# A change to a kernel

A Trainium2 kernel in raw Bass. Each change is traced through the code before it is run; then its result is given, and at the end why.

## The inputs

From the reference program:

~~~python
kernel_name = 'mk_hybrid_d1_jaxref_r8_5093e1'
~~~

The reference program's inputs, by name, type and shape:

~~~text
L0_attn_a_x: float32 [8, 256, 128]
L0_attn_a_Win: float32 [128, 512]
L0_attn_a_bin: float32 [512]
L0_attn_a_Wx: float32 [256, 40]
L0_attn_a_bx: float32 [40]
L0_attn_a_Wdt: float32 [8, 256]
L0_attn_a_bdt: float32 [256]
L0_attn_a_A_log: float32 [256, 16]
L0_attn_a_Dp: float32 [256]
L0_attn_a_Wout: float32 [256, 128]
L0_attn_a_bout: float32 [128]
L0_attn_b_ternary_factor_u: float32 [1024, 128]
L0_attn_b_ternary_factor_v: float32 [1024, 128]
L0_ffn_Wp1: float32 [128, 128]
L0_ffn_bp1: float32 [128]
L0_ffn_Wp2: float32 [128, 8]
L0_ffn_bp2: float32 [8]
L0_ffn_W1: float32 [8, 128, 256]
L0_ffn_b1: float32 [8, 256]
L0_ffn_W2: float32 [8, 256, 128]
L0_ffn_b2: float32 [8, 128]
L0_ffn_Wo: float32 [128, 128]
L0_ffn_bo: float32 [128]
~~~

## The kernel

This version passes the check below. Parts that the changes do not touch are left out, as marked.

~~~python
from contextlib import ExitStack
import concourse.bass as bass
from concourse import mybir
F32 = mybir.dt.float32
BF16 = mybir.dt.bfloat16
F32R = mybir.dt.float32r
U32 = mybir.dt.uint32
U8 = mybir.dt.uint8
ALU = mybir.AluOpType
ACT = mybir.ActivationFunctionType
AX = mybir.AxisListType.X
P = 128
E_CONST = 2.718281828459045
LOG1P_SPLIT = 2.0 ** -7
def wait(eng, sem, value):
    if not isinstance(value, int) or value > 0:
        eng.wait_ge(sem, value)
class Chain:
    def __init__(self, eng, sem, base):
        self.eng, self.sem, self.count = eng, sem, base
# ... lines 21 to 24 left out
def build(nc, x_in, Win, bin_, Wx, bx, Wdt, bdt, A_log, Dp, Wout, bout, Uf, Vf,
          Wp1, bp1, Wp2, bp2, W1, b1, W2, b2, Wo, bo, out):
    B, S, D = x_in.shape
    DI, NS = A_log.shape
    RK = Wdt.shape[0]
    KD = DI // P
    HB = B // 2
    HT = HB * S
    NBK = HT // 512
# ... lines 34 to 36 left out
    E, _, FH = W1.shape
    SB = S // P
    SCALE = 0.03125
    NIN = 2 * DI // P
    NBC = 2 * NS
    PARTS = 3 * NBC
    ROWS = NIN + 2 * KD + 4
    CB_BIN, CB_DT, CB_DP = 0, NIN, NIN + KD
    CB_BOUT, CB_BO, CB_BP1, CB_BX = ROWS - 4, ROWS - 3, ROWS - 2, ROWS - 1
    assert D == P and S == 256 and NP == 8 and KD == 2 and E == 8 and FH == 2 * P and NBK == 2
    RT_STEPS = 10
    with ExitStack() as ctx:
        def sb(name, shape, dt=F32):
            return ctx.enter_context(nc.sbuf_tensor(name, shape, dt))
        def sem(name):
            return ctx.enter_context(nc.semaphore(name))
        ps = ctx.enter_context(nc.psum_tensor("ps", [P, 8 * 512], F32))
        def bank(i, n=512, at=0):
            return ps[:, 512 * i + at:512 * i + at + n]
        x = sb("x", [P, B * S])
        hT = sb("hT", [P, B * S])
        hs = sb("hs", [P, 2 * HB * P])
        gT = sb("gT", [P, HT])
        ident = sb("ident", [P, P])
# ... lines 61 to 68 stand in the diff
        b12rows = sb("b12rows", [E, 3 * P])
        b12all = sb("b12all", [P, E, 3])
        win = sb("win", [P, 2 * DI])
        wx = sb("wx", [P, KD, PARTS + RK])
        wdt = sb("wdt", [PARTS + RK, DI])
        alog = sb("alog", [P, KD * NS])
        wout = sb("wout", [P, KD, P])
        uvnat = sb("uvnat", [P, 2, NP, P])
# ... lines 77 to 91 stand in the diff
        b12s = sb("b12s", [P, B, 3])
        gf = sb("gf", [P, 2, 2, S])
        rT = sb("rT", [P, 2 * S])
        negA = sb("negA", [P, KD * NS])
        diagD = sb("diagD", [P, KD, P])
        bo3 = sb("bo3", [P, 1])
        with ExitStack() as scan_ctx:
            def early(name, shape, dt=F32):
                return scan_ctx.enter_context(nc.sbuf_tensor(name, shape, dt))
            xs = early("xs", [P, KD, HT])
            zs = early("zs", [P, KD, HT])
            eb = early("eb", [P, KD, HT])
            lnb = early("lnb", [P, KD, HT])
            delta = early("delta", [P, KD, HT])
            u = early("u", [P, KD, HT])
            poly = early("poly", [P, 2, HT])
            small = early("small", [P, HT], U8)
            bcf = early("bcf", [PARTS + RK, HT])
            res = early("res", [PARTS, HT])
            parts = early("parts", [PARTS, HT], BF16)
            mid = early("mid", [PARTS, HT], BF16)
            dA = early("dA", [P, 2, HB, S])
            dBu = early("dBu", [P, 2, HT])
# ... lines 115 to 121 stand in the diff
        v12T_pair = [sb(f"v12T_pair{n}", [P, 2, 2 * S], F32R) for n in range(2)]
        uvT = sb("uvT", [P, 2, 2 * S])
        nat = sb("nat", [P, 2, 4, P])
# ... lines 125 to 128 left out
        ld_rows, ld_mamba, ld_late, ld_nat, ld_scan = (
            sem("ld_rows"), sem("ld_mamba"), sem("ld_late"), sem("ld_nat"), sem("ld_scan"))
        k_pool, k_dve, k_rows, k_cols, k_b12, k_b12c = (
            sem("k_pool"), sem("k_dve"), sem("k_rows"), sem("k_cols"), sem("k_b12"), sem("k_b12c"))
        k_expA, k_nat, k_natlow, k_uvf, k_uvfT, k_split, k_hTlow = (
            sem("k_expA"), sem("k_nat"), sem("k_natlow"), sem("k_uvf"), sem("k_uvfT"), sem("k_split"), sem("k_hTlow"))
        m_poly, m_polypool, m_partspool = sem("m_poly"), sem("m_polypool"), sem("m_partspool")
        fin_g, fin_gT, fin_xp, fin_x = sem("fin_g"), sem("fin_gT"), sem("fin_xp"), sem("fin_x")
# ... lines 137 to 145 stand in the diff
        s_B = [sem(f"s_B{r}") for r in range(2)]
        s_C = [sem(f"s_C{r}") for r in range(2)]
        s_Csb = [sem(f"s_Csb{r}") for r in range(2)]
        s_uB = [[sem(f"s_uB{r}{k}") for k in range(2)] for r in range(2)]
        s_dA = [[sem(f"s_dA{r}{k}") for k in range(2)] for r in range(2)]
        s_scan = [[sem(f"s_scan{r}{k}") for k in range(2)] for r in range(2)]
        s_hC = [[sem(f"s_hC{r}{k}") for k in range(2)] for r in range(2)]
        s_sum = [[sem(f"s_sum{r}{k}") for k in range(2)] for r in range(2)]
# ... lines 154 to 166 left out
        a_qhT = [sem(f"a_qhT{r}") for r in range(2)]
        a_pv = [sem(f"a_pv{r}") for r in range(2)]
        a_v12h = [sem(f"a_v12h{r}") for r in range(2)]
# ... lines 170 to 183 stand in the diff
            return not isinstance(v, int)
        def at(v, scale, n):
            return bass.ds(v * scale, n) if runtime(v) else slice(v * scale, v * scale + n)
        def prev_batch(b):
            return bass.ds(b * S - S, S) if runtime(b) else slice((b - 1) * S, b * S)
# ... lines 189 to 195 left out
        def _(sp):
# ... lines 197 to 201 left out
            for i in range(3):
                sp.dma_start(wx[:, :, i * NBC:(i + 1) * NBC], wx_v[:, :, RK:]).then_inc(ld_mamba, 16)
            sp.dma_start(wx[:, :, PARTS:], wx_v[:, :, 0:RK]).then_inc(ld_mamba, 16)
            sp.dma_start(wdt[PARTS:PARTS + RK, :], Wdt).then_inc(ld_mamba, 16)
# ... lines 206 to 212 stand in the diff
            def load_expert(f, i):
# ... lines 214 to 220 stand in the diff
                    wait(sp, f_h, 2 * j - 1 + s)
                    sp.dma_start(w1s[:, s, :], W1[bass.ds(e, 1), :, :].rearrange("a p n -> p (a n)")).then_inc(w1_ld[s], 16)
                    sp.dma_start(b12s[:, at(2 * i + s, 1, 1), :], b12all[:, bass.ds(e, 1), :]).then_inc(w1_ld[s], 16)
                for s in range(2):
                    wait(sp, f_r, 2 * j - 1 + s)
                    sp.dma_start(w2s[:, s, :, :], W2[bass.ds(chosen[s], 1), :, :].rearrange("a (c p) n -> p (a c) n", p=P))\
                        .then_inc(w2_ld[s], 16)
            sp.wait_ge(k_b12c, 1)
            load_expert(0, 0)
            with sp.Fori(1, 4) as i:
                load_expert(0, i)
# ... lines 232 to 242 stand in the diff
                return pool.tensor_scalar(dst, src, 1.0, 0.0, ALU.mult, ALU.add)
            k = Chain(pool, k_pool, 0)
            k(pool.memset(ident[:], 0.0))
            k(pool.affine_select(out=ident[:], in_=ident[:], compare_op=ALU.not_equal, fill=1.0, base=0,
# ... lines 247 to 255 left out
            def ln_rstd_(c, nb):
                n = SB * nb
                pool.wait_ge(ln_mv, c + 1)
                pool.tensor_tensor(veps[:, 0:n], mv[:, 0:n, 1], eps[:, 0:n], ALU.add).then_inc(ln_eps, 1)
                pool.wait_ge(ln_eps, c + 1)
# ... lines 261 to 268 stand in the diff
            def split_weights():
                pool.wait_ge(ld_nat, 32)
                copy(uvnat_pair[0][:], uvnat[:]).then_inc(k_nat, 1)
                pool.wait_ge(k_nat, 1)
                pool.tensor_tensor(uvnat_pair[1][:], uvnat[:], uvnat_pair[0][:].bitcast(F32), ALU.subtract)\
# ... lines 274 to 281 left out
            def front(g):
                k_ = Chain(pool, m_partspool, 4 * g)
# ... lines 284 to 290 left out
                k_ = Chain(pool, m_polypool, 3 * g)
# ... lines 292 to 298 left out
            def scan_step(J, r):
                for k in range(2):
                    pool.wait_ge(s_scan[r][k], J + 1)
                    if k == 0:
                        pool.wait_ge(s_Csb[r], J + 1)
                    wait(pool, s_sum[1 - r][k], J + r)
                    pool.tensor_tensor(hC[:, k], h[:, k], Csb[:, r], ALU.mult).then_inc(s_hC[r][k], 1)
            for g in range(2):
                J0 = g * NS // 2
# ... lines 308 to 320 stand in the diff
                    split_stream(i - 1)
            split_stream(3)
# ... lines 323 to 329 left out
            def batch(b, first=False, last=False):
                prepare(pool, b)
                for p in range(NP):
# ... lines 333 to 336 left out
                    if not first and p == 5:
                        rt_exp(RT_AT - 1 + b, 1)
            qh_step(0, 0)
            batch(0, first=True)
            with pool.Fori(1, B - 1) as b:
                batch(b)
# ... lines 343 to 348 stand in the diff
            act.dma_start(rows[CB_DT:CB_DT + KD, :], bdt.rearrange("(c p) -> c p", p=P)).then_inc(ld_rows, 16)
            act.dma_start(rows[CB_DP:CB_DP + KD, :], Dp.rearrange("(c p) -> c p", p=P)).then_inc(ld_rows, 16)
            act.dma_start(rows[CB_BOUT:CB_BOUT + 1, :], bout.rearrange("(c p) -> c p", p=P)).then_inc(ld_rows, 16)
# ... lines 352 to 362 left out
            def ln_copy(c, nb, tok, src):
                act.wait_ge(ln_tp, c + 1)
                act.activation(hT[:, tok], src, ACT.Copy).then_inc(ln_hT, 1)
            def fin_copy(f, nb, src, bias, scale):
                wait(act, fin_xp, f)
                act.activation(gT[:, 0:nb * S], src, ACT.Identity, bias=bias, scale=scale).then_inc(fin_gT, 1)
            def rt_gelu(r, nb, src):
                act.wait_ge(rt_r1, r + 1)
                act.activation(g1[:, 0:nb], src, ACT.Gelu, bias=cols[:, CB_BP1:CB_BP1 + 1]).then_inc(rt_g, 1)
# ... lines 372 to 381 left out
            def scan_step(J, r, j, first=False):
                for k in range(2):
                    if first:
                        act.wait_ge(m_u, 2 * g + k + 1)
                    wait(act, s_scan[1 - r][k], J + r)
                    n = k * NS + r + 2 * j
                    act.activation(dA[:, k, :, 1:], delta[:, k].rearrange("p (b s) -> p b s", s=S)[:, :, 1:],
                                   ACT.Exp, scale=negA[:, at(n, 1, 1)]).then_inc(s_dA[r][k], 1)
# ... lines 390 to 427 stand in the diff
                    wait(act, f_r, 2 * j - 1 + s)
                    act.wait_ge(f_h, 2 * j + s + 1)
                    for c in range(2):
                        ins = act.activation(gf[:, s, c], bank(s, S, c * S), ACT.Gelu,
                                             bias=b12s[:, at(2 * i + s, 1, 1), c])
                    ins.then_inc(f_g, 1)
            def ffn_fin(f, fi):
# ... lines 435 to 445 stand in the diff
                    wait(act, a_qh[(p - 1) % 2][i], cnt(act, b, p - 1))
                    act.activation(tau[:, i], bank(i), ACT.Tanh, scale=0.5).then_inc(a_tau[p % 2][i], 1)
            def uvT_step(b, p):
                act.wait_ge(a_uv[p % 2], cnt(act, b, p))
                wait(act, a_nt[p % 2], cnt(act, b, p - 2))
# ... lines 451 to 491 left out
        def _(pe):
            def turn(dst, src, n=P):
                return pe.transpose(dst, src, ident[0:n, 0:n])
            def ln_turn(c, nb, dst):
                pe.wait_ge(ln_h, c + 1)
                for i in range(SB * nb):
                    ins = turn(dst[:, i * P:(i + 1) * P], hs[:, i * P:(i + 1) * P])
                ins.then_inc(ln_tp, 1)
            def fin_turn(f, nb, dst):
                pe.wait_ge(fin_gT, f + 1)
                for i in range(SB * nb):
                    ins = turn(dst[:, i * P:(i + 1) * P], gT[:, i * P:(i + 1) * P])
# ... lines 504 to 516 stand in the diff
            for c in range(3):
                ins = turn(bank(6, E, c * E), b12rows[:, c * P:(c + 1) * P], E)
# ... lines 519 to 522 left out
            def bcast(J, r, j, which):
                if which == 0:
                    wait(pe, s_uB[1 - r][1], J + r)
                else:
                    wait(pe, s_Csb[1 - r], J + r)
                row = which * NS + r + 2 * j
                for nb in range(NBK):
# ... lines 530 to 613 stand in the diff
                    pe.wait_ge(w1_ld[s], 32 * j + 32)
                    wait(pe, f_g, 2 * j - 1 + s)
                    for c in range(2):
                        ins = pe.matmul(bank(s, S, c * S), w1s[:, s, c * P:(c + 1) * P],
                                        hT[:, bass.ds(i * 2 * S + s * S, S) if runtime(i) else slice((2 * i + s) * S, (2 * i + s + 1) * S)],
                                        start=True, stop=True)
                    ins.then_inc(f_h, 1)
            def ffn_second(f, i):
                j = 4 * f + i
                for s in range(2):
                    pe.wait_ge(w2_ld[s], 16 * j + 16)
                    wait(pe, f_rT, 2 * j - 1 + s)
                    pe.wait_ge(f_g, 2 * j + s + 1)
                    for c in range(2):
                        ins = pe.matmul(bank(2 + 3 * s, S), w2s[:, s, c, :], gf[:, s, c], start=(c == 0), stop=(c == 1))
                    ins.then_inc(f_r, 1)
            def ffn_out(f, i):
                pe.wait_ge(f_rT, 2 * (4 * f + i) + 2)
                pe.matmul(bank(3), wo[:], rT[:], start=True, stop=True).then_inc(fin_g, 1)
# ... lines 633 to 643 stand in the diff
                    ins = pe.matmul(dst, stationary[i], moving[j], start=start and n == 0, stop=stop and n == 2)
                return ins
# ... lines 646 to 698 left out
            def batch(b, first=False, last=False):
                prepare(pe, b)
                for p in range(NP):
# ... lines 702 to 720 left out
                    if not first:
                        if p == 1:
                            pe.wait_ge(fin_x, FIN_AT + b)
                        if p == 3:
                            pe.wait_ge(ln_hT, LN_AT + b)
                        if p == 4:
                            pe.wait_ge(rt_g, RT_AT + b)
                        if p == 5:
                            pe.wait_ge(rt_d, RT_AT + b)
# ... lines 730 to 737 stand in the diff
            turn_uv(0, 0)
            pe.wait_ge(ln_hT, LN_F1 + 4)
# ... lines 740 to 761 left out
        def _(dve):
            def ln_stats(c, nb, blk):
                for i in range(SB * nb):
                    ins = dve.bn_stats(stats[:, i, :], x[:, blk(i)])
                ins.then_inc(ln_stat, 1)
                wait(dve, ln_h, c)
                dve.wait_ge(ln_stat, c + 1)
                dve.sem_inc(dve_passed, 1)
                for i in range(SB * nb):
                    ins = dve.bn_aggr(mv[:, i, :], stats[:, i, :])
                ins.then_inc(ln_mv, 1)
            def ln_norm(c, nb, blk, xh=None):
                wait(dve, ln_tp, c)
                dve.wait_ge(ln_rstd, c + 1)
                for i in range(SB * nb):
                    ins = dve.tensor_scalar(hs[:, i * P:(i + 1) * P], x[:, blk(i)], mv[:, i, 0:1], rstd[:, i:i + 1],
                                            ALU.subtract, ALU.mult)
                ins.then_inc(ln_h, 1)
                if xh is not None:
                    dve.wait_ge(ln_h, c + 1)
                    whole = blk(0, SB * nb)
                    dve.tensor_tensor(x[:, whole], x[:, whole], hs[:, 0:SB * nb * P], ALU.add).then_inc(ln_xh, 1)
            def fin_add(f, nb, tok, src):
                dve.wait_ge(fin_xp, f + 1)
                dve.tensor_tensor(x[:, tok], src, x[:, tok], ALU.add).then_inc(fin_x, 1)
                dve.wait_ge(fin_x, f + 1)
# ... lines 788 to 812 stand in the diff
                        return bass.ds(start * P + i * P, n * P)
                    return slice((start + i) * P, (start + i + n) * P)
                return blk
            dve.memset(dA[:, :, :, 0], 0.0).then_inc(k_dve, 1)
# ... lines 817 to 828 left out
            def scan_step(J, r):
                for k in range(2):
                    if k == 0:
                        dve.wait_ge(s_B[r], J + 1)
                    wait(dve, s_scan[1 - r][k], J + r)
                    dve.tensor_tensor(dBu[:, k], ps[:, 0:HT], u[:, k], ALU.mult).then_inc(s_uB[r][k], 1)
                    dve.wait_ge(s_dA[r][k], J + 1)
                    dve.wait_ge(s_uB[r][k], J + 1)
# ... lines 837 to 869 stand in the diff
                with dve.Fori(J0 + 1, J0 + NS // 2) as J:
# ... lines 871 to 886 stand in the diff
                    if s == 0:
                        wait(dve, fin_g, 2 + j)
                    dve.wait_ge(f_r, 2 * j + s + 1)
                    dve.tensor_scalar(rT[:, s * S:(s + 1) * S], bank(2 + 3 * s, S), b12s[:, at(2 * i + s, 1, 1), 2],
# ... lines 891 to 901 stand in the diff
                wait(dve, a_f[p % 2], cnt(dve, b, p - 2))
                dve.wait_ge(a_pr[p % 2], cnt(dve, b, p))
                dve.tensor_scalar(uvT_pair[0][:, p % 2], bank(5), SCALE, None, ALU.mult).then_inc(a_uvh[p % 2], 1)
# ... lines 905 to 972 left out
~~~

## The check

Each version is built for the chip and then run in the instruction-level simulator with its race detector on. The run must end, and the outputs must be finite and agree with the reference within bounds. A version can fail by a data race, a semaphore race, a deadlock, NaN or inf, wrong values, a read of memory that it has not written, or a refusal by the build. The simulator fills memory that was never written with NaN and refuses most reads of bytes that still belong to an earlier tile.

## Change 1, to the kernel above

~~~diff
--- before.py
+++ after.py
@@ -61,8 +61,8 @@
         sel32 = sb("sel32", [PARTS, NBC], BF16)
         sel = sb("sel", [PARTS, NBC, P], BF16)
         neghalf = sb("neghalf", [P, 2 * HB])
-        econst = sb("econst", [1, HB * E])
-        iota8 = sb("iota8", [1, E])
+        econst = sb("econst", [B, E])
+        iota8 = sb("iota8", [B, E])
         eps = sb("eps", [P, 2 * HB])
         rows = sb("rows", [ROWS, P])
         cols = sb("cols", [P, ROWS])
@@ -77,15 +77,15 @@
         uvnat_pair = [sb(f"uvnat_pair{n}", [P, 2, NP, P], F32R) for n in range(2)]
         wp1 = sb("wp1", [P, P])
         wp2 = sb("wp2", [P, E])
-        bp2r = sb("bp2r", [1, E])
+        bp2r = sb("bp2r", [B, E])
         wo = sb("wo", [P, P])
         stats = sb("stats", [P, 2 * HB, 6])
         mv = sb("mv", [P, 2 * HB, 2])
         veps = sb("veps", [P, 2 * HB])
         rstd = sb("rstd", [P, 2 * HB])
-        g1 = sb("g1", [P, HB])
-        rt = sb("rt", [1, 6, HB, E])
-        rs = sb("rs", [1, 6, HB])
+        g1 = sb("g1", [P, B])
+        rt = sb("rt", [B, 6, E])
+        rs = sb("rs", [B, 6])
         idx = sb("idx", [1, 2 * B], U32)
         w1s = sb("w1s", [P, 2, FH])
         w2s = sb("w2s", [P, 2, 2, P])
@@ -115,7 +115,7 @@
             h = early("h", [P, 2, HT])
             hC = early("hC", [P, 2, HT])
             Csb = early("Csb", [P, 2, HT])
-            yT = eb
+            yT = early("yT", [P, KD, HT])
         uvfT = [sb(f"uvfT{n}", [P, 2, CR], F32R) for n in range(2)]
         hT_pair = [sb(f"hT_pair{n}", [P, B * S], F32R) for n in range(2)]
         uvT_pair = [sb(f"uvT_pair{n}", [P, 2, 2 * S], F32R) for n in range(2)]
@@ -137,9 +137,10 @@
         ln_stat, ln_mv, ln_eps, ln_rstd, ln_h, ln_xh, ln_tp, ln_hT = (
             sem("ln_stat"), sem("ln_mv"), sem("ln_eps"), sem("ln_rstd"), sem("ln_h"), sem("ln_xh"),
             sem("ln_tp"), sem("ln_hT"))
-        rt_r1, rt_g, rt_r2, rt_d, rt_pow, rt_idx, rt_chain = (
+        rt_r1, rt_g, rt_r2, rt_d, rt_pow, rt_idx, rt_chain, rt_row = (
             sem("rt_r1"), sem("rt_g"), sem("rt_r2"), sem("rt_d"), sem("rt_pow"), sem("rt_idx"),
-            sem("rt_chain"))
+            sem("rt_chain"), sem("rt_row"))
+        rt_turned = sem("rt_turned")
         m_inp, m_silu, m_xp, m_bcf, m_parts, m_chain, m_dt, m_abs, m_e, m_ln, m_rel, m_u, m_y = (
             sem("m_inp"), sem("m_silu"), sem("m_xp"), sem("m_bcf"), sem("m_parts"), sem("m_chain"),
             sem("m_dt"), sem("m_abs"), sem("m_e"), sem("m_ln"), sem("m_rel"), sem("m_u"), sem("m_y"))
@@ -170,14 +171,14 @@
         a_v12 = [sem(f"a_v12{r}") for r in range(2)]
         a_g = [sem(f"a_g{r}") for r in range(2)]
         pool_passed, dve_passed = sem("pool_passed"), sem("dve_passed")
-        st_out = sem("st_out")
+        st_out, st_last = sem("st_out"), sem("st_last")
         xv = x[:].rearrange("p (b k d) -> p b k d", b=B, k=SB)
         x_dram = x_in.rearrange("b (k p) d -> p b k d", p=P)
         out_dram = out.rearrange("b (k p) d -> p b k d", p=P)
         hTv = hT[:].rearrange("p (b s) -> p b s", s=S)
         LN_A0, LN_A1, LN_F1, LN_AT = 0, 2, 4, 8
         FIN_A, FIN_F1, FIN_AT, FIN_F2 = 0, 2, 6, 14
-        RT_A, RT_AT = 0, 2
+        RT_A, RT_AT = 0, 1
         XH_A, XH_AT = 0, 2
         block = ctx.enter_context(nc.Block())
         def runtime(v):
@@ -206,7 +207,7 @@
             sp.dma_start(wout[:], Wout.rearrange("(k p) n -> p k n", p=P)).then_inc(ld_late, 16)
             sp.dma_start(wp1[:], Wp1).then_inc(ld_late, 16)
             sp.dma_start(wp2[:], Wp2).then_inc(ld_late, 16)
-            sp.dma_start(bp2r[:], bp2.rearrange("(a e) -> a e", a=1)).then_inc(ld_late, 16)
+            sp.dma_start(bp2r[:], bp2.rearrange("(a e) -> a e", a=1).to_broadcast([B, E])).then_inc(ld_late, 16)
             sp.dma_start(wo[:], Wo).then_inc(ld_late, 16)
             sp.dma_start(uvnat[:, 0], Uf.rearrange("(c p) d -> p c d", p=P)).then_inc(ld_nat, 16)
             sp.dma_start(uvnat[:, 1], Vf.rearrange("(c p) d -> p c d", p=P)).then_inc(ld_nat, 16)
@@ -214,7 +215,7 @@
                 j = 4 * f + i
                 chosen = []
                 for s in range(2):
-                    wait(sp, rt_idx, (RT_A + 2 if runtime(i) or i >= 2 else RT_A + 1) if f == 0 else RT_AT + 2 * i + s + 1)
+                    wait(sp, rt_idx, RT_A + 1 if f == 0 else RT_AT + 2 * i + s + 1)
                     chosen.append(sp.value_load(idx[0:1, at(2 * i + (f * B + s), 1, 1)], min_val=0, max_val=E - 1))
                 for s in range(2):
                     e = chosen[s]
@@ -232,11 +233,10 @@
             load_expert(1, 0)
             with sp.Fori(1, 4) as i:
                 load_expert(1, i)
-                sp.wait_ge(fin_x, FIN_F2 + i)
-                sp.dma_start(out_dram[:, bass.ds(2 * i - 2, 2)], xv[:, bass.ds(2 * i - 2, 2)]).then_inc(st_out, 16)
             sp.wait_ge(fin_x, FIN_F2 + 4)
-            sp.dma_start(out_dram[:, B - 2:B], xv[:, B - 2:B]).then_inc(st_out, 16)
-            sp.wait_ge(st_out, 16 * 4)
+            sp.dma_start(out_dram[:, B - 2:B], xv[:, B - 2:B]).then_inc(st_last, 16)
+            sp.wait_ge(st_out, 16 * 3)
+            sp.wait_ge(st_last, 16)
         @block.gpsimd
         def _(pool):
             def copy(dst, src):
@@ -261,8 +261,7 @@
                 pool.tensor_tensor(rstd[:, 0:n], veps[:, 0:n], neghalf[:, 0:n], ALU.pow).then_inc(ln_rstd, 1)
             def rt_exp(r, nb):
                 pool.wait_ge(rt_d, r + 1)
-                pool.tensor_tensor(rt[:, 2, 0:nb], econst[:, 0:nb * E].rearrange("a (b e) -> a b e", e=E),
-                                   rt[:, 1, 0:nb], ALU.pow).then_inc(rt_pow, 1)
+                pool.tensor_tensor(rt[0:nb, 2], econst[0:nb], rt[0:nb, 1], ALU.pow).then_inc(rt_pow, 1)
             for g in range(2):
                 ln_rstd_(LN_A0 + g, HB)
             k(copy(sel[:], sel32[:].unsqueeze(2).to_broadcast([PARTS, NBC, P])))
@@ -308,13 +307,15 @@
                 if g == 0:
                     split_weights()
                 front(g)
+                if g:
+                    ln_rstd_(LN_A1, HB)
                 for r in range(2):
                     scan_step(J0, r)
                 with pool.Fori(J0 + 1, J0 + NS // 2) as J:
                     for r in range(2):
                         scan_step(J, r)
-                ln_rstd_(LN_A1 + g, HB)
-                rt_exp(RT_A + g, HB)
+            ln_rstd_(LN_A1 + 1, HB)
+            rt_exp(RT_A, B)
             for i in range(4):
                 ln_rstd_(LN_F1 + i, 2)
                 if i:
@@ -343,6 +344,9 @@
             batch(B - 1, last=True)
             ln_rstd_(LN_AT + B - 1, 1)
             rt_exp(RT_AT + B - 1, 1)
+            for i in range(3):
+                pool.wait_ge(fin_x, FIN_F2 + i + 1)
+                pool.dma_start(out_dram[:, 2 * i:2 * i + 2], xv[:, 2 * i:2 * i + 2]).then_inc(st_out, 16)
         @block.scalar
         def _(act):
             act.dma_start(rows[0:NIN, :], bin_.rearrange("(c p) -> c p", p=P)).then_inc(ld_rows, 16)
@@ -390,38 +394,47 @@
                 act.wait_ge(s_C[r], J + 1)
                 wait(act, s_hC[r][1], J)
                 act.copy(Csb[:, r], ps[:, 2 * 512:2 * 512 + HT]).then_inc(s_Csb[r], 1)
+            def tail_first(g):
+                act.wait_ge(fin_g, FIN_A + g + 1)
+                fin_copy(FIN_A + g, HB, ps[:, 4 * 512:4 * 512 + HT], cols[:, CB_BOUT:CB_BOUT + 1], 1.0)
             for g in range(2):
                 for t in range(2 * NIN):
                     mc, nb = (t % 2) + 2 * (t // 4), (t // 2) % 2
                     dst = (xs if mc < KD else zs)[:, mc % KD, nb * 512:(nb + 1) * 512]
+                    if t == 4:
+                        wait(act, m_y, 2 * g)
                     act.wait_ge(m_inp, 8 * g + t + 1)
-                    act.activation(dst, bank(t % 4), ACT.Silu, bias=cols[:, CB_BIN + mc:CB_BIN + mc + 1])\
+                    act.activation(dst, bank(t), ACT.Silu, bias=cols[:, CB_BIN + mc:CB_BIN + mc + 1])\
                         .then_inc(m_silu, 1)
                 act.preload_act_table_set("natural_log_exp_and_others")
                 for k in range(KD):
+                    dt = ps[:, (2 - 2 * k) * 512:(4 - 2 * k) * 512]
                     act.wait_ge(m_dt, 2 * g + k + 1)
-                    act.activation(eb[:, k], ps[:, (4 + 2 * k) * 512:(6 + 2 * k) * 512], ACT.Abs,
-                                   bias=cols[:, CB_DT + k:CB_DT + k + 1]).then_inc(m_abs, 1)
+                    act.activation(eb[:, k], dt, ACT.Abs, bias=cols[:, CB_DT + k:CB_DT + k + 1]).then_inc(m_abs, 1)
+                    act.activation(delta[:, k], dt, ACT.Relu, bias=cols[:, CB_DT + k:CB_DT + k + 1]).then_inc(m_rel, 1)
                 for k in range(KD):
                     act.wait_ge(m_abs, 2 * g + k + 1)
                     act.activation(eb[:, k], eb[:, k], ACT.Exp, scale=-1.0).then_inc(m_e, 1)
                 for k in range(KD):
                     act.wait_ge(m_e, 2 * g + k + 1)
                     act.activation(lnb[:, k], eb[:, k], ACT.Ln, bias=1.0).then_inc(m_ln, 1)
+                if g:
+                    tail_first(0)
                 J0 = g * NS // 2
                 for r in range(2):
                     scan_step(J0, r, 0, first=True)
+                    if g and r == 0:
+                        ln_copy(LN_A1, HB, slice(0, HT), ps[:, 4 * 512:4 * 512 + HT])
                 with act.Fori(1, NS // 2) as j:
                     for r in range(2):
                         scan_step(j + J0, r, j)
-                act.wait_ge(fin_g, FIN_A + g + 1)
-                fin_copy(FIN_A + g, HB, ps[:, 0:HT], cols[:, CB_BOUT:CB_BOUT + 1], 1.0)
-                ln_copy(LN_A1 + g, HB, slice(g * HT, (g + 1) * HT), ps[:, 0:HT])
-                rt_gelu(RT_A + g, HB, bank(2, HB))
+            tail_first(1)
             for i in range(8):
                 low, w, c = i // 4, i // 2 % 2, i % 2
                 act.wait_ge(k_uvf, i + 1)
-                act.copy(uvfT[low][:, w, c * 512:(c + 1) * 512], bank(4 + i % 4)).then_inc(k_uvfT, 1)
+                act.copy(uvfT[low][:, w, c * 512:(c + 1) * 512], bank(i % 4)).then_inc(k_uvfT, 1)
+            ln_copy(LN_A1 + 1, HB, slice(HT, 2 * HT), ps[:, 4 * 512:4 * 512 + HT])
+            rt_gelu(RT_A, B, bank(6, B))
             def ffn_gelu(f, i):
                 j = 4 * f + i
                 for s in range(2):
@@ -435,11 +448,14 @@
                 act.wait_ge(fin_g, fi - (B if f else 0) + 1)
                 fin_copy(fi, 2, bank(3), bo3[:, 0:1], 0.3)
             ffn_gelu(0, 0)
-            with act.Fori(1, 4) as i:
+            ffn_fin(0, FIN_F1)
+            ffn_gelu(0, 1)
+            with act.Fori(2, 4) as i:
                 ffn_fin(0, FIN_F1 + i - 1)
                 ffn_gelu(0, i)
-                ln_copy(LN_F1 + i - 1, 2, bass.ds(i * 2 * S - 2 * S, 2 * S), bank(7))
+                ln_copy(LN_F1 + i - 2, 2, bass.ds(i * 2 * S - 4 * S, 2 * S), bank(7))
             ffn_fin(0, FIN_F1 + 3)
+            ln_copy(LN_F1 + 2, 2, slice(4 * S, 6 * S), bank(7))
             def tanh_step(b, p):
                 for i in range(2):
                     act.wait_ge(a_f[p % 2], cnt(act, b, p))
@@ -504,13 +520,11 @@
                 ins.then_inc(fin_xp, 1)
             def rt_first(c, r, nb, b, dst):
                 pe.wait_ge(ln_hT, c + 1)
-                last = hTv[:, at(b, 1, nb), S - 1] if runtime(b) or nb == 1 else hTv[:, b:b + nb, S - 1]
+                last = hTv[:, at(b, 1, nb), S - 1]
                 pe.matmul(dst[:, 0:nb], wp1[:], last, start=True, stop=True).then_inc(rt_r1, 1)
             def rt_second(r, nb, dst):
                 pe.wait_ge(rt_g, r + 1)
-                for i in range(nb):
-                    ins = pe.matmul(dst[0:1, 64 + i * E:64 + (i + 1) * E], g1[:, i:i + 1], wp2[:], start=True, stop=True)
-                ins.then_inc(rt_r2, 1)
+                pe.matmul(dst[0:nb, 64:64 + E], g1[:, 0:nb], wp2[:], start=True, stop=True).then_inc(rt_r2, 1)
             pe.wait_ge(k_pool, 2)
             pe.wait_ge(ld_rows, 16 * 13)
             turn(bank(7, ROWS), rows[:], ROWS).then_inc(k_rows, 1)
@@ -530,84 +544,116 @@
                     ins = pe.matmul(bank(2 * which + nb), sel[:, at(row, 1, 1), :].rearrange("q a m -> q (a m)"),
                                     parts[:, nb * 512:(nb + 1) * 512], start=True, stop=True)
                 ins.then_inc((s_B if which == 0 else s_C)[r], 1)
-            def add_up(J, r, stop=False):
-                for k in range(2):
-                    pe.wait_ge(s_hC[r][k], J + 1)
-                    for nb in range(NBK):
-                        ins = pe.matmul(bank(4 + 2 * k + nb), ident[:], hC[:, k, nb * 512:(nb + 1) * 512],
-                                        start=False, stop=stop)
-                    ins.then_inc(s_sum[r][k], 1)
-            for g in range(2):
-                pe.wait_ge(ln_hT, LN_A0 + 1 if g == 0 else LN_A1 + 1)
-                if g:
-                    pe.wait_ge(rt_d, RT_A + g)
-                for t in range(2 * NIN):
-                    mc, nb = (t % 2) + 2 * (t // 4), (t // 2) % 2
-                    if t >= 4:
-                        pe.wait_ge(m_silu, 8 * g + t - 3)
-                    if t == 4 and g == 0:
-                        pe.wait_ge(ln_hT, LN_A0 + 2)
-                    pe.matmul(bank(t % 4), win[:, mc * P:(mc + 1) * P], hT[:, g * HT + nb * 512:g * HT + (nb + 1) * 512],
-                              start=True, stop=True).then_inc(m_inp, 1)
-                    if t in (4, 5):
-                        nb = t - 4
-                        pe.wait_ge(m_silu, 8 * g + 2 * nb + 2)
-                        for k in range(KD):
-                            ins = pe.matmul(ps[0:PARTS + RK, (4 + nb) * 512:(5 + nb) * 512], wx[:, k, :],
-                                            xs[:, k, nb * 512:(nb + 1) * 512], start=(k == 0), stop=(k == KD - 1))
-                        ins.then_inc(m_xp, 1)
+            def add_up(J, r, k, stop=False):
+                pe.wait_ge(s_hC[r][k], J + 1)
+                for nb in range(NBK):
+                    ins = pe.matmul(bank(4 + 2 * k + nb), ident[:], hC[:, k, nb * 512:(nb + 1) * 512],
+                                    start=False, stop=stop)
+                ins.then_inc(s_sum[r][k], 1)
+            def in_projection(g, t):
+                mc, nb = (t % 2) + 2 * (t // 4), (t // 2) % 2
+                pe.matmul(bank(t), win[:, mc * P:(mc + 1) * P], hT[:, g * HT + nb * 512:g * HT + (nb + 1) * 512],
+                          start=True, stop=True).then_inc(m_inp, 1)
+            def x_projection(g, nb):
+                pe.wait_ge(m_silu, 8 * g + 2 * nb + 2)
+                for k in range(KD):
+                    ins = pe.matmul(bank(nb)[0:PARTS + RK, :], wx[:, k, :], xs[:, k, nb * 512:(nb + 1) * 512],
+                                    start=(k == 0), stop=(k == KD - 1))
+                ins.then_inc(m_xp, 1)
+            def dt_projection(g):
+                pe.wait_ge(m_silu, 8 * g + 4)
+                pe.wait_ge(m_bcf, 2 * g + NBK)
                 for k in range(KD):
                     for nb in range(NBK):
-                        pe.wait_ge(m_bcf, 2 * g + NBK)
-                        ins = pe.matmul(bank(4 + 2 * k + nb), wdt[PARTS:PARTS + RK, k * P:(k + 1) * P],
+                        ins = pe.matmul(bank(2 - 2 * k + nb), wdt[PARTS:PARTS + RK, k * P:(k + 1) * P],
                                         bcf[PARTS:PARTS + RK, nb * 512:(nb + 1) * 512], start=True, stop=True)
                     ins.then_inc(m_dt, 1)
+            def first_rows(g):
                 pe.wait_ge(m_parts, g + 1)
+                pe.wait_ge(k_pool, 11)
+                pe.wait_ge(m_rel, 2 * g + KD)
+                for which in range(2):
+                    bcast(g * NS // 2, 0, 0, which)
+            def states(g):
                 J0 = g * NS // 2
-                pe.wait_ge(m_silu, 8 * g + 8)
-                pe.wait_ge(k_pool, 11)
-                for which in range(2):
-                    bcast(J0, 0, 0, which)
-                pe.wait_ge(k_dve, 3)
                 for k in range(KD):
-                    pe.wait_ge(m_abs, 2 * g + k + 1)
-                    pe.wait_ge(m_rel, 2 * g + k + 1)
                     for nb in range(NBK):
                         pe.matmul(bank(4 + 2 * k + nb), diagD[:, k, :], xs[:, k, nb * 512:(nb + 1) * 512],
                                   start=True, stop=False)
                 for which in range(2):
                     bcast(J0, 1, 0, which)
-                add_up(J0, 0)
+                for k in range(KD):
+                    add_up(J0, 0, k)
                 with pe.Fori(1, NS // 2) as j:
                     J = pe.snap(j + J0)
                     for which in range(2):
                         bcast(J, 0, j, which)
-                    add_up(J - 1, 1)
+                    for k in range(KD):
+                        add_up(J - 1, 1, k)
                     for which in range(2):
                         bcast(J, 1, j, which)
-                    add_up(J, 0)
-                add_up(J0 + NS // 2 - 1, 1, stop=True)
+                    for k in range(KD):
+                        add_up(J, 0, k)
+            def out_projection(g):
                 pe.wait_ge(ld_late, 16 * 5)
+                pe.wait_ge(m_y, 2 * g + 2)
                 for nb in range(NBK):
                     for k in range(KD):
-                        pe.wait_ge(m_y, 2 * g + k + 1)
-                        ins = pe.matmul(bank(nb), wout[:, k, :], yT[:, k, nb * 512:(nb + 1) * 512],
+                        ins = pe.matmul(bank(4 + nb), wout[:, k, :], yT[:, k, nb * 512:(nb + 1) * 512],
                                         start=(k == 0), stop=(k == KD - 1))
                 ins.then_inc(fin_g, 1)
-                fin_turn(FIN_A + g, HB, ps[:, 2 * 512:2 * 512 + HT])
-                ln_turn(LN_A1 + g, HB, ps[:, 0:HT])
-                rt_first(LN_A1 + g, RT_A + g, HB, g * HB, bank(2))
-                rt_second(RT_A + g, HB, bank(2))
+                fin_turn(FIN_A + g, HB, ps[:, 6 * 512:6 * 512 + HT])
+            pe.wait_ge(ln_hT, LN_A0 + 1)
+            for t in range(4):
+                in_projection(0, t)
+            for nb in range(NBK):
+                x_projection(0, nb)
+            pe.wait_ge(ln_hT, LN_A0 + 2)
+            pe.wait_ge(k_b12c, 1)
+            for t in range(4, 8):
+                in_projection(0, t)
+            dt_projection(0)
+            first_rows(0)
+            pe.wait_ge(m_silu, 8)
+            pe.wait_ge(k_dve, 3)
+            states(0)
+            J_END = NS // 2
+            pe.wait_ge(s_uB[1][1], J_END)
+            pe.wait_ge(s_Csb[1], J_END)
+            for t in range(4):
+                in_projection(1, t)
+            for k in range(KD):
+                add_up(J_END - 1, 1, k, stop=True)
+                x_projection(1, k)
+            pe.wait_ge(m_y, 2)
+            for t in range(4, 8):
+                in_projection(1, t)
+            dt_projection(1)
+            pe.wait_ge(m_silu, 16)
+            out_projection(0)
+            first_rows(1)
+            ln_turn(LN_A1, HB, ps[:, 4 * 512:4 * 512 + HT])
+            pe.wait_ge(ln_hT, LN_A1 + 1)
+            pe.wait_ge(fin_x, FIN_A + 1)
+            states(1)
+            for k in range(KD):
+                add_up(2 * J_END - 1, 1, k, stop=True)
+            out_projection(1)
             pe.wait_ge(k_natlow, 1)
             for i in range(8):
                 low, w, c = i // 4, i // 2 % 2, i % 2
                 if low:
                     pe.wait_ge(k_uvfT, i - 3)
                 for n in range(4):
-                    ins = turn(bank(4 + i % 4, P, n * P), uvnat_pair[low][:, w, 4 * c + n, :].bitcast(F32))
+                    ins = turn(bank(i % 4, P, n * P), uvnat_pair[low][:, w, 4 * c + n, :].bitcast(F32))
                 ins.then_inc(k_uvf, 1)
+            ln_turn(LN_A1 + 1, HB, ps[:, 4 * 512:4 * 512 + HT])
+            pe.wait_ge(fin_x, FIN_A + 2)
+            rt_first(LN_A1 + 1, RT_A, B, 0, bank(6))
+            rt_second(RT_A, B, bank(6))
+            pe.wait_ge(rt_row, 1)
+            turn(bank(6, B, P)[0:1, :], rs[:, 4:5], B).then_inc(rt_turned, 1)
             pe.wait_ge(k_uvfT, 8)
-            pe.wait_ge(rt_d, RT_A + 2)
             def ffn_hidden(f, i):
                 j = 4 * f + i
                 for s in range(2):
@@ -633,11 +679,15 @@
             ffn_hidden(0, 0)
             ffn_second(0, 0)
             ffn_out(0, 0)
-            with pe.Fori(1, 4) as i:
+            ffn_hidden(0, 1)
+            fin_turn(FIN_F1, 2, bank(4))
+            ffn_second(0, 1)
+            ffn_out(0, 1)
+            with pe.Fori(2, 4) as i:
                 ffn_hidden(0, i)
                 fin_turn(FIN_F1 - 1 + i, 2, bank(4))
                 ffn_second(0, i)
-                ln_turn(LN_F1 - 1 + i, 2, bank(7))
+                ln_turn(LN_F1 - 2 + i, 2, bank(7))
                 ffn_out(0, i)
             def split_matmul(dst, stationary, moving, start=True, stop=True):
                 for n, (i, j) in enumerate(((0, 0), (0, 1), (1, 0))):
@@ -730,8 +780,10 @@
                     if not (last and p == NP - 1):
                         turn_uv(b, p + 1)
             fin_turn(FIN_F1 + 3, 2, bank(4))
+            ln_turn(LN_F1 + 2, 2, bank(7))
             pe.wait_ge(k_hTlow, 1)
             project(0, 0)
+            pe.wait_ge(ln_hT, LN_F1 + 3)
             ln_turn(LN_F1 + 3, 2, bank(7))
             project(0, 1)
             messages(0, 0)
@@ -788,25 +840,27 @@
             def rt_logits(r, nb, src):
                 k = Chain(dve, rt_chain, r * RT_STEPS)
                 dve.wait_ge(rt_r2, r + 1)
-                k(dve.tensor_tensor(rt[:, 0, 0:nb], src[0:1, 64:64 + nb * E].rearrange("a (b e) -> a b e", e=E),
-                                    bp2r[:].unsqueeze(1).to_broadcast([1, nb, E]), ALU.add))
-                k(dve.tensor_reduce(rs[:, 0, 0:nb], rt[:, 0, 0:nb], AX, ALU.max))
-                dve.tensor_tensor(rt[:, 1, 0:nb], rt[:, 0, 0:nb], rs[:, 0, 0:nb].unsqueeze(2).to_broadcast([1, nb, E]),
-                                  ALU.subtract).then_inc(rt_d, 1)
+                k(dve.tensor_tensor(rt[0:nb, 0], src[0:nb, 64:64 + E], bp2r[0:nb], ALU.add))
+                k(dve.tensor_reduce(rs[0:nb, 0:1], rt[0:nb, 0], AX, ALU.max))
+                dve.tensor_tensor(rt[0:nb, 1], rt[0:nb, 0], rs[0:nb, 0:1].to_broadcast([nb, E]), ALU.subtract)\
+                    .then_inc(rt_d, 1)
             def rt_choose(r, nb, col):
                 k = Chain(dve, rt_chain, r * RT_STEPS + 2)
                 dve.wait_ge(rt_pow, r + 1)
-                k(dve.tensor_reduce(rs[:, 1, 0:nb], rt[:, 2, 0:nb], AX, ALU.add))
-                k(dve.reciprocal(rs[:, 2, 0:nb], rs[:, 1, 0:nb]))
-                k(dve.tensor_tensor(rt[:, 3, 0:nb], rt[:, 2, 0:nb], rs[:, 2, 0:nb].unsqueeze(2).to_broadcast([1, nb, E]),
-                                    ALU.mult))
-                k(dve.tensor_reduce(rs[:, 3, 0:nb], rt[:, 3, 0:nb], AX, ALU.max))
-                k(dve.tensor_tensor(rt[:, 4, 0:nb], rt[:, 3, 0:nb], rs[:, 3, 0:nb].unsqueeze(2).to_broadcast([1, nb, E]),
-                                    ALU.is_ge))
-                k(dve.tensor_scalar(rt[:, 4, 0:nb], rt[:, 4, 0:nb], -float(E), None, ALU.mult))
-                k(dve.tensor_tensor(rt[:, 5, 0:nb], rt[:, 4, 0:nb], iota8[:].unsqueeze(1).to_broadcast([1, nb, E]), ALU.add))
-                k(dve.tensor_reduce(rs[:, 4, 0:nb], rt[:, 5, 0:nb], AX, ALU.min))
-                dve.tensor_copy(idx[:, col], rs[:, 4, 0:nb]).then_inc(rt_idx, 1)
+                k(dve.tensor_reduce(rs[0:nb, 1:2], rt[0:nb, 2], AX, ALU.add))
+                k(dve.reciprocal(rs[0:nb, 2:3], rs[0:nb, 1:2]))
+                k(dve.tensor_tensor(rt[0:nb, 3], rt[0:nb, 2], rs[0:nb, 2:3].to_broadcast([nb, E]), ALU.mult))
+                k(dve.tensor_reduce(rs[0:nb, 3:4], rt[0:nb, 3], AX, ALU.max))
+                k(dve.tensor_tensor(rt[0:nb, 4], rt[0:nb, 3], rs[0:nb, 3:4].to_broadcast([nb, E]), ALU.is_ge))
+                k(dve.tensor_scalar(rt[0:nb, 4], rt[0:nb, 4], -float(E), None, ALU.mult))
+                k(dve.tensor_tensor(rt[0:nb, 5], rt[0:nb, 4], iota8[0:nb], ALU.add))
+                k(dve.tensor_reduce(rs[0:nb, 4:5], rt[0:nb, 5], AX, ALU.min))
+                if nb == 1:
+                    dve.tensor_copy(idx[:, col], rs[0:1, 4:5]).then_inc(rt_idx, 1)
+                else:
+                    dve.sem_inc(rt_row, 1)
+                    dve.wait_ge(rt_turned, 1)
+                    dve.tensor_copy(idx[:, col], bank(6, nb, P)[0:1, :]).then_inc(rt_idx, 1)
             def blocks(start, scale=1):
                 def blk(i, n=1):
                     if runtime(start):
@@ -837,33 +891,46 @@
                     wait(dve, s_hC[1 - r][k], J + r)
                     dve.tensor_tensor_scan(h[:, k], dA[:, k].rearrange("p b s -> p (b s)"), dBu[:, k], 0.0,
                                            ALU.mult, ALU.add).then_inc(s_scan[r][k], 1)
+            def xp_copy(g, nb):
+                dve.wait_ge(m_xp, 2 * g + nb + 1)
+                dve.tensor_scalar(bcf[:, nb * 512:(nb + 1) * 512], bank(nb)[0:PARTS + RK, :],
+                                  cols[0:PARTS + RK, CB_BX:CB_BX + 1], None, ALU.add).then_inc(m_bcf, 1)
+            def gated(g, k):
+                dve.wait_ge(s_sum[1][k], (g + 1) * NS // 2)
+                dve.tensor_tensor(yT[:, k], ps[:, (4 + 2 * k) * 512:(6 + 2 * k) * 512], zs[:, k], ALU.mult)\
+                    .then_inc(m_y, 1)
             FRONT = 9
+            def series(g, k, k_):
+                dve.wait_ge(m_e, 2 * g + k + 1)
+                e = eb[:, k]
+                k_(dve.tensor_scalar(small[:], e, LOG1P_SPLIT, None, ALU.is_lt))
+                if k == 0:
+                    k_(dve.tensor_scalar(dBu[:, 0], e, 1.0 / 3.0, -0.5, ALU.mult, ALU.add))
+                    k_(dve.tensor_tensor(dBu[:, 1], dBu[:, 0], e, ALU.mult))
+                    k_(dve.scalar_tensor_tensor(out=poly[:, 0], in0=dBu[:, 1], scalar=1.0, in1=e, op0=ALU.add,
+                                                op1=ALU.mult))
+                else:
+                    dve.wait_ge(m_poly, g + 1)
+            def finish_delta(g, k, k_):
+                dve.wait_ge(m_ln, 2 * g + k + 1)
+                k_(dve.copy_predicated(lnb[:, k], small[:], poly[:, k]))
+                k_(dve.tensor_tensor(delta[:, k], delta[:, k], lnb[:, k], ALU.add))
+                dve.tensor_tensor(u[:, k], delta[:, k], xs[:, k], ALU.mult).then_inc(m_u, 1)
+            xp_banks = ps[:, 6 * 512:6 * 512 + HT]
+            for nb in range(NBK):
+                xp_copy(0, nb)
             for g in range(2):
                 k_ = Chain(dve, m_chain, g * FRONT)
-                for nb in range(NBK):
-                    dve.wait_ge(m_xp, 2 * g + nb + 1)
-                    dve.tensor_scalar(bcf[:, nb * 512:(nb + 1) * 512], ps[0:PARTS + RK, (4 + nb) * 512:(5 + nb) * 512],
-                                      cols[0:PARTS + RK, CB_BX:CB_BX + 1], None, ALU.add).then_inc(m_bcf, 1)
-                for k in range(KD):
-                    dve.wait_ge(m_abs, 2 * g + k + 1)
-                    dve.tensor_scalar(delta[:, k], ps[:, (4 + 2 * k) * 512:(6 + 2 * k) * 512],
-                                      cols[:, CB_DT + k:CB_DT + k + 1], 0.0, ALU.add, ALU.max).then_inc(m_rel, 1)
-                for k in range(KD):
-                    dve.wait_ge(m_e, 2 * g + k + 1)
-                    e = eb[:, k]
-                    k_(dve.tensor_scalar(small[:], e, LOG1P_SPLIT, None, ALU.is_lt))
-                    if k == 0:
-                        k_(dve.tensor_scalar(dBu[:, 0], e, 1.0 / 3.0, -0.5, ALU.mult, ALU.add))
-                        k_(dve.tensor_tensor(dBu[:, 1], dBu[:, 0], e, ALU.mult))
-                        k_(dve.scalar_tensor_tensor(out=poly[:, 0], in0=dBu[:, 1], scalar=1.0, in1=e, op0=ALU.add,
-                                                    op1=ALU.mult))
-                    else:
-                        dve.wait_ge(m_poly, g + 1)
-                    dve.wait_ge(m_ln, 2 * g + k + 1)
-                    k_(dve.copy_predicated(lnb[:, k], small[:], poly[:, k]))
-                    k_(dve.tensor_tensor(delta[:, k], delta[:, k], lnb[:, k], ALU.add))
-                    dve.tensor_tensor(u[:, k], delta[:, k], xs[:, k], ALU.mult).then_inc(m_u, 1)
+                series(g, 0, k_)
+                if g:
+                    fin_add(FIN_A, HB, slice(0, HT), xp_banks)
+                    ln_stats(LN_A1, HB, blocks(0))
+                finish_delta(g, 0, k_)
+                series(g, 1, k_)
+                finish_delta(g, 1, k_)
                 dve.wait_ge(m_u, 2 * g + 2)
+                if g:
+                    ln_norm(LN_A1, HB, blocks(0), xh=XH_A)
                 J0 = g * NS // 2
                 for r in range(2):
                     scan_step(J0, r)
@@ -871,16 +938,15 @@
                     for r in range(2):
                         scan_step(J, r)
                 for k in range(KD):
-                    dve.wait_ge(s_sum[1][k], J0 + NS // 2)
-                    dve.tensor_tensor(yT[:, k], ps[:, (4 + 2 * k) * 512:(6 + 2 * k) * 512], zs[:, k], ALU.mult)\
-                        .then_inc(m_y, 1)
-                fin_add(FIN_A + g, HB, slice(g * HT, (g + 1) * HT), ps[:, 2 * 512:2 * 512 + HT])
-                ln_stats(LN_A1 + g, HB, blocks(g * 2 * HB))
-                ln_norm(LN_A1 + g, HB, blocks(g * 2 * HB), xh=XH_A + g)
-                if g == 0:
-                    dve.wait_ge(ld_late, 16 * 5)
-                rt_logits(RT_A + g, HB, bank(2))
-                rt_choose(RT_A + g, HB, slice(g * HB, (g + 1) * HB))
+                    gated(g, k)
+                    if g == 0:
+                        xp_copy(1, k)
+            fin_add(FIN_A + 1, HB, slice(HT, 2 * HT), xp_banks)
+            ln_stats(LN_A1 + 1, HB, blocks(2 * HB))
+            ln_norm(LN_A1 + 1, HB, blocks(2 * HB), xh=XH_A + 1)
+            dve.wait_ge(ld_late, 16 * 5)
+            rt_logits(RT_A, B, bank(6))
+            rt_choose(RT_A, B, slice(0, B))
             def ffn_bias(f, i):
                 j = 4 * f + i
                 for s in range(2):
@@ -891,11 +957,15 @@
                                       None, ALU.add).then_inc(f_rT, 1)
             ffn_bias(0, 0)
             dve.wait_ge(ln_xh, XH_A + 2)
-            with dve.Fori(1, 4) as i:
+            fin_add(FIN_F1, 2, slice(0, 2 * S), bank(4))
+            ln_stats(LN_F1, 2, blocks(0))
+            ffn_bias(0, 1)
+            with dve.Fori(2, 4) as i:
+                ln_norm(LN_F1 - 2 + i, 2, blocks(i * 4 - 8))
                 fin_add(FIN_F1 - 1 + i, 2, bass.ds(i * 2 * S - 2 * S, 2 * S), bank(4))
                 ln_stats(LN_F1 - 1 + i, 2, blocks(i * 4 - 4))
                 ffn_bias(0, i)
-                ln_norm(LN_F1 - 1 + i, 2, blocks(i * 4 - 4))
+            ln_norm(LN_F1 + 2, 2, blocks(8))
             fin_add(FIN_F1 + 3, 2, slice(6 * S, 8 * S), bank(4))
             ln_stats(LN_F1 + 3, 2, blocks(12))
             def uv_step(b, p):
~~~

### Trace

1. The hunks, in order.
- econst, iota8, bp2r, rt, rs become row-per-batch `[B, ...]`; g1 becomes `[P, B]`.
- `yT = eb` becomes its own early tensor.
- Semaphores rt_row, rt_turned, st_last are new; RT_AT goes from 2 to 1.
- bp2 is loaded broadcast; SP waits rt_idx at RT_A + 1.
- Stores 0..2 move to the Pool queue; the last uses st_last.
- rt_exp, ln_rstd_ on Pool move.
- ACT: silu from bank(t), Relu makes delta, tail_first, uvfT from banks 0-3, FFN peeled.
- PE: scan split into helpers, group 1's front overlapping group 0's tail, tails in banks 4-7, a transpose of rs, FFN LN one trip later.
- DVE: xp_copy, gated, series, finish_delta, one router for 8 batches, FFN LN delayed.

2. Sizes. NBK == 2 gives HT = 1024, HB = 4, B = 8. yT adds 2·1024·4 = 8 KiB. The early tensors come to about 117 KiB with it and the printed others to about 75 KiB, against about 208 usable. Some tensors are left out, so the total cannot be formed exactly; the visible room is over 10 KiB.

3. Overlay. uvfT is allocated after scan_ctx, so uvfT may share bytes with xs and zs. ACT writes it after `act.wait_ge(k_uvf, i + 1)`; PE increments that after `pe.wait_ge(m_y, 2 * g + 2)` with g = 1, that is m_y ≥ 4. Both gated reads of zs, and all diagonal reads of xs, precede that.

4. Front of group 0. in_projection t = 0..3 fills banks 0-3. x_projection(0, 0) writes bank 0 after m_silu ≥ 2 and (0, 1) writes bank 1 after m_silu ≥ 4; silu of t = 0 and t = 1 has read them. t = 4..7 use banks 4-7 after ln_hT ≥ 2 and k_b12c ≥ 1. Could the row transpose in bank 7 still be unread? The cols copy is among left-out lines, but silu uses `cols` as bias and PE has already waited m_silu ≥ 4, so a silu that has its bias follows that copy.

5. dt. k = 0 goes to banks 2,3, k = 1 to banks 0,1 (`2 - 2 * k + nb`); ACT reads `(2 - 2 * k) * 512`, the same. PE waits m_silu ≥ 4 and m_bcf ≥ 2, so silu and xp_copy are done there. first_rows waits m_rel ≥ 2, and the Relu of k = 1 is last on ACT's FIFO to read these banks. delta reaches DVE after m_ln, later on the same queue. Softplus as relu plus ln(1 + exp(-|v|)) keeps its value.

6. Turn from group 0 to 1. s_uB[1][1] ≥ 8 and s_Csb[1] ≥ 8 mean the final broadcasts are read, so banks 0-3 are free for t = 0..3. ACT overwrites xs; its readers (u on DVE, x_projection and diagD on PE) are earlier. zs is protected by `if t == 4: wait(act, m_y, 2 * g)`, which is 2. Banks 4-7 are rewritten only after m_y ≥ 2. bcf is rewritten after m_xp ≥ 3, which PE raises after dt_projection(0) and all group-0 broadcasts.

7. Is there a cycle in group 1? DVE does gated(0,0), xp_copy(1,0), gated(0,1), xp_copy(1,1); PE gives add_up k then x_projection(1, k). m_bcf reaches 4, dt runs, ACT runs Abs to Ln without DVE, then tail_first(0) waits fin_g ≥ 1. PE's out_projection(0) gives it after m_silu ≥ 16, then fin_turn waits fin_gT ≥ 1. DVE's fin_add gets fin_xp ≥ 1 and ln_stats raises ln_mv to 3. Pool passes front(1), where the printed DVE counterpart needs m_poly, then ln_rstd_(LN_A1). PE turns into banks 4,5; ACT takes scan_step r = 0 (s_C[0] comes from first_rows) and then ln_copy. states(1) waits ln_hT ≥ 3 and fin_x ≥ 1, freeing banks 4-7. No wait points backwards.

8. Chain counts. series and finish_delta give 4 + 2 + 1 + 2 = 9 = FRONT. The router gives 2 + 8 = 10 = RT_STEPS, so r = 1 starts at 10.

9. Tail of group 1. tail_first(1) needs fin_g ≥ 2. The uv transposes go to banks 0-3, whose readers finished before m_y ≥ 4; for i ≥ 4, k_uvfT ≥ i - 3 protects reuse. ln_turn writes banks 4,5 after fin_gT ≥ 2. rt_first writes bank 6 after fin_x ≥ 2.

10. Router. rt_second is one matmul `g1[:, 0:8]` by wp2, output `[8, 8]`, matching bp2r `[8, 8]`, whose load is covered by ld_late ≥ 80 (five DMAs). Is rs complete when PE transposes? rt_row comes from a sequencer increment, which the Trainium skill's PSUM page says is no completion signal for work in flight. Chain's body is left out, but each chained step reads its predecessor's output, so it is the wait; the idx copy relied on that same closing wait. PE writes bank 6 columns 128..135 partition 0; DVE waits rt_turned ≥ 1 and copies 8 values to idx columns 0..7. The operands `[8,1]` and ident `[8,8]` are legal fp32. The fills of econst and iota8 are left out; whether iota8 is equal in each row cannot be read.

11. RT_AT = 1: batch b waits rt_d ≥ 1 + b, counting the one group router and b earlier batches. SP's rt_idx ≥ 1 covers all eight f = 0 choices. Removed rt_d ≥ RT_A + 2: w1_ld already depends on idx.

12. FFN. PE i = 2: fin_turn(3) overwrites bank 4; DVE's fin_add(2) precedes ffn_bias(0, 1), and ffn_out(0, 1) waited f_rT ≥ 4. i = 3: ln_turn(5) overwrites bank 7; fin_gT ≥ 5 comes from ACT after ln_copy(4). After the loop fin_gT ≥ 6 follows ln_copy(5), so ln_turn(6) is safe; ln_turn(7) follows `pe.wait_ge(ln_hT, LN_F1 + 3)`. DVE norms 4, 5, 6 run at i = 2, 3 and after, each before the next stats, whose `wait(dve, ln_h, c)` ahead of bn_aggr waits for that norm, so mv is not overwritten early. Pool's ln_rstd_(6) needs ln_mv ≥ 7, from i = 3's stats, which need ln_rstd ≥ 6 and ln_tp ≥ 5 through norm 5 and fin_xp ≥ 5 through fin_add(4): no cycle.

13. Stores. Pool waits fin_x ≥ 15, 16, 17 for pairs 0, 1, 2, the same thresholds as before; SP waits 48 on st_out and 16 on st_last. Full totals only, no partial count is relied on.

14. Weighing: no printed line fails. The riskiest new access is the rs transpose into bank 6, closed by rt_row and rt_turned; next is silu's overwrite of zs, closed by m_y. The left-out iota8 fill is the residual doubt. The forecast is a pass.

Verdict before the run: it passes the check (chance of passing: 83 in 100).

### Result

The version passed the check.

## Why change 1 passed

A near version failed with a semaphore race:

~~~text
SemaphoreRace: SP (I-343) increments semaphore 227:st_out from 48 to 64 and is not ordered after Pool (I-4668)'s wait for it >= 48, which can be met by Pool (I-773) (incremented it to 16), Pool (I-775) (incremented it to 32), Pool (I-777) (incremented it to 48) and also by Pool (I-775) (incremented it to 32), Pool (I-777) (incremented it to 48) and this update: on hardware the wait may pass after either.
~~~

From that version to this one:

~~~diff
--- before.py
+++ after.py
@@ -172,5 +172,5 @@
         a_g = [sem(f"a_g{r}") for r in range(2)]
         pool_passed, dve_passed = sem("pool_passed"), sem("dve_passed")
-        st_out = sem("st_out")
+        st_out, st_last = sem("st_out"), sem("st_last")
         xv = x[:].rearrange("p (b k d) -> p b k d", b=B, k=SB)
         x_dram = x_in.rearrange("b (k p) d -> p b k d", p=P)
@@ -235,6 +235,7 @@
                 load_expert(1, i)
             sp.wait_ge(fin_x, FIN_F2 + 4)
-            sp.dma_start(out_dram[:, B - 2:B], xv[:, B - 2:B]).then_inc(st_out, 16)
-            sp.wait_ge(st_out, 16 * 4)
+            sp.dma_start(out_dram[:, B - 2:B], xv[:, B - 2:B]).then_inc(st_last, 16)
+            sp.wait_ge(st_out, 16 * 3)
+            sp.wait_ge(st_last, 16)
         @block.gpsimd
         def _(pool):
~~~

The riskiest seam is the split of the output stores between two queues. Pool issues three stores, each with `.then_inc(st_out, 16)`, and SP issues the last, waiting only for `fin_x` at `FIN_F2 + 4`. Nothing printed makes SP's store wait for Pool's to be counted.

In the near version SP's store also raised `st_out`. The message names Pool's wait for `>= 48`: it can be met by I-773, I-775 and I-777, or by I-775, I-777 and SP's I-343. The second set reaches 48 while I-773 is outstanding. That Pool wait is not in the printed lines, so its origin is unseen; only the message shows it.

`st_out, st_last = sem("st_out"), sem("st_last")` closes it. SP's store now raises only `st_last`, so 48 on `st_out` needs all three Pool stores, 3 × 16. SP waits `16 * 3` on one and 16 on the other.

The rule behind the message: an increment that a `>=` wait did not count, and that could stand in for one it counted, must be ordered after the wait or after the increments that the wait counted. The Trainium skill's DMA page gives the hardware reason: DMAs in flight that share a semaphore can fill each other's count, and only the full total shows that all landed. Before the change all four stores were SP's, with a single wait for `16 * 4`. The chip was not run.

The trace in hindsight. The forecast was right. Step 13 touches the deciding place: 48 on `st_out` and 16 on `st_last`, full totals. It does not say why SP's store needs its own semaphore, and step 14 instead ranks the bank 6 transpose and the `zs` overwrite as riskiest. Step 6's value 8 rests on `NS` of 16, which the printed shape of `L0_attn_a_A_log` gives; step 2's size sum leans on it too. Step 10 rested on `Chain`'s left-out body and on unseen fills of `econst` and `iota8`; the pass settles both for the simulator's inputs.

To carry over. When stores that shared one completion semaphore are split over two issuing engines, check for every wait, those not written in the kernel included, whether an increment from the other engine could stand in for one it needs; give each engine's stores their own semaphore, as here.
